# A change to a kernel

A Trainium2 kernel in raw Bass. Each change is traced through the code before it is run; then its result is given, and at the end why.

## The inputs

From the reference program:

~~~python
kernel_name = 'mk_conv_preact_d2_conv_nchw768_r2_ae757d'
~~~

The reference program's inputs, by name, type and shape:

~~~text
x: float32 [8, 384, 32, 32]
L0_conv_w_qkv: float32 [1152, 384]
L0_conv_w_proj: float32 [384, 384]
L0_conv_b_proj: float32 [384]
L1_conv_proj_w: float32 [384, 384, 3, 3]
L1_conv_proj_b: float32 [384]
L1_conv_off_w: float32 [18, 384, 3, 3]
L1_conv_off_b: float32 [18]
L1_conv_mask_w: float32 [9, 384, 3, 3]
L1_conv_mask_b: float32 [9]
L1_conv_gamma: float32 [384]
L1_conv_beta: float32 [384]
~~~

## The kernel

This version passes the check below. Parts that the changes do not touch are left out, as marked.

~~~python
import concourse.bass as bass
from concourse import mybir
from contextlib import ExitStack
import numpy as np
BATCH, CH, HW, PIX = 8, 384, 32, 1024
PART = 128
CT = CH // PART
HEADS, HD = 8, 48
PAIRS = HEADS // 2
HEAD_B = 64
PAIR_ROWS = HEAD_B + HD
GN_GROUPS = 32
GN_EPS, BN_EPS = 1e-5, 1e-5
TAPS, KX, KY = 9, 3, 3
MAX_OFF = HW // 4
NEAR_OFF = 3
OFF_CH = 3 * TAPS
LO_ROW, GRID_ROW = 32, 64
ONES_ROW = GRID_ROW + 2 * TAPS
HALF = 512
QT = PIX // PART
TILE_ROWS = HW // QT
VCOL = 2 * HD + 1
SCALE = HD ** -0.5
W_SCALE = 256.0
W_UN = 1.0 / W_SCALE
MAX_ROW, MAX_UNIT = HD, 16.0
PAD = HW + 2
MCOLS = (TILE_ROWS + 2 * MAX_OFF) * HW
STEPS = HEADS * QT
TAP_STEPS = TAPS * QT
def tap_segments(j, ky, reach=MAX_OFF):
    if (j, ky) == (0, 0):
        reach = MAX_OFF
    first = max(0, TILE_ROWS * j + 1 - ky - reach)
    last = min(HW - 1, TILE_ROWS * j + TILE_ROWS + reach - ky)
    lo, hi = first * HW, (last + 1) * HW
    segs = []
    if lo < HALF:
        segs.append((lo, min(hi, HALF)))
    if hi > HALF:
        segs.append((max(lo, HALF), hi))
    return segs
def made_segments(j, ky, reach=MAX_OFF):
    segs = tap_segments(j, ky, reach)
    if len(segs) == len(tap_segments(j, ky)):
        return segs
    (lo, hi), = segs
    mid = lo + (hi - lo) // HW // 2 * HW
    return [(lo, mid), (mid, hi)]
def pair_chunks(i):
    return [(("qk", i, w, h), "AD") for w in range(2) for h in range(2)] \
        + [(("max", i, n), "D") for n in range(4 * QT)] + [(("maxT", i), "A")]
def start_chunks():
    return [(("gn", 0), "D")] + [(("v", n), "AD") for n in range(QT)] + pair_chunks(0)
PREP_AT = {0: ("pos", 0), 1: ("pos", 1), 2: ("mask", 0), 3: ("mask", 1), 4: ("hx", 0), 5: ("hx", 1)}
PREP_READER = {"pos": "A", "mask": "D", "hx": "A"}
def start_at(step):
    names = [n for n, _ in start_chunks()]
    maxima = names[13:13 + 4 * QT]
    if step == 1:
        return names[0:1], []
    if 5 <= step < 9:
        n = 1 + 2 * (step - 5)
        return names[n:n + 1], names[n + 1:n + 2]
    if 9 <= step < 13:
        return names[step:step + 1], []
    if step >= 13:
        return maxima[4 * QT * (step - 13) // 11:4 * QT * (step - 12) // 11], []
    return [], []
STATS_AT = {0: (0, 1, 2, 3, 4, 5)}
RSTD_AT, SHIFT_AT = 1, 2
NORM_AT = {2: (0, 1), 3: (2,)}
SPLIT_AT = {3: (0,), 4: (1, 2)}
BIAS_AT = {14: (0,), 16: (1,), 18: (2,)}
def column_chunks(last):
    reader = dict(start_chunks())
    out = []
    for ky in range(KY):
        for j in range(QT):
            end = last and ky == KY - 1
            if not (end and j == QT - 1):
                nj, nky = (j + 1, ky) if j < QT - 1 else (0, (ky + 1) % KY)
                out += [(("hy", ky, j, n), "D") for n in range(len(tap_segments(nj, nky)))]
            if j in PREP_AT and not end:
                out.append((("prep", ky) + PREP_AT[j], PREP_READER[PREP_AT[j][0]]))
            ahead, after = start_at(ky * QT + j) if last else ([], [])
            out += [(n, reader[n]) for n in ahead]
            if not (end and j == QT - 1):
                out.append((("z", ky, j), "AD"))
            out += [(n, reader[n]) for n in after]
    if last:
        out.append((("maxT", 0), "A"))
    return out
START = start_chunks()
BEFORE_TAPS = sum((pair_chunks(i) for i in range(1, PAIRS)), []) \
    + [(("oT", t, h), "AD") for t in range(CT) for h in range(2)] \
    + [(("proj", t, h), "D") for t in range(CT) for h in range(2)] \
    + [(("gn", 1), "D")] + [(("conv", h), "A") for h in range(2)] + [(("comb",), "AD")] \
    + [(("first",) + PREP_AT[j], PREP_READER[PREP_AT[j][0]]) for j in range(4)] + [(("reach",), "D")] \
    + [(("first",) + PREP_AT[j], PREP_READER[PREP_AT[j][0]]) for j in range(4, 6)] \
    + [(("first", "hy"), "D"), (("first", "z"), "AD")]
COLUMN, LAST_COLUMN = column_chunks(False), column_chunks(True)
PER_BATCH = BEFORE_TAPS + (KX - 1) * COLUMN + LAST_COLUMN
if len(PER_BATCH) % 2:
    BEFORE_TAPS = [("pass", "")] + BEFORE_TAPS
    PER_BATCH = [("pass", "")] + PER_BATCH
if len(COLUMN) % 2 or len(tap_segments(0, 0)) != 1:
    raise ValueError("a column's chunks must pair up")
def reads(chunks, who):
    return sum(r != "" if who == "F" else who in r for _, r in chunks)
class Section:
    def __init__(self, chunks, ahead, before, batch=0, column=0):
        self.chunks, self.before, self.start = chunks, before, len(ahead)
        self.index = {n: g for g, (n, _) in enumerate(chunks)}
        self.base = {w: batch * reads(PER_BATCH, w) + column * reads(COLUMN, w) + reads(ahead, w) for w in "FAD"}
    def at(self, name, who):
        return self.base[who] + reads(self.chunks[:self.index[name] + 1], who)
    def bank(self, name):
        return (self.start + self.index[name]) % 2
    def replaced(self, name):
        g = self.index[name] - 2
        if g >= 0:
            return [(w, self.base[w] + reads(self.chunks[:g + 1], w)) for w in self.chunks[g][1]]
        if not self.before:
            return []
        after = self.before[len(self.before) + g + 1:]
        return [(w, self.base[w] - reads(after, w)) for w in self.before[g][1]]
def start_section():
    return Section(START, [], [])
def before_taps(b):
    return Section(BEFORE_TAPS, START, START[-2:], b)
def column_section(b, kx):
    return Section(COLUMN, START + BEFORE_TAPS, BEFORE_TAPS[-2:], b, kx)
def last_column(b):
    return Section(LAST_COLUMN, START + BEFORE_TAPS + (KX - 1) * COLUMN, COLUMN[-2:], b)
# ... lines 137 to 139 left out
POOL_STEPS = [s for s in range(STEPS) if s % 3 != 0]
DVE_STEPS = [s for s in range(STEPS) if s % 3 == 0]
NEXT_AT = [[] for _ in range(2 * QT)]
# ... lines 143 to 147 left out
TRANSPOSE_AT = {4: [("oT", 0, 0)], 5: [("oT", 0, 1)], 6: [("oT", 1, 0)], 7: [("oT", 1, 1)]}
def next_chunks(i, s16):
    if i + 1 == PAIRS:
        return TRANSPOSE_AT.get(s16, [])
    return [(n[0], i + 1) + n[1:] for n in NEXT_AT[s16]]
START_LINKS, BATCH_LINKS = 6, 20
PER_LINKS = START_LINKS + BATCH_LINKS
FIRST_SEGS = 1
COLUMN_SEGS = sum(n[0] == "hy" for n, _ in COLUMN)
PER_SEGS = FIRST_SEGS + (KX - 1) * COLUMN_SEGS + sum(n[0] == "hy" for n, _ in LAST_COLUMN)
PER_SAMPLED = TAP_STEPS + 1
PER_HATS, PER_SPLIT_HATS = 2 * TAPS, 2 * (TAPS - 1)
BOTH = HEAD_B + OFF_CH
def build(nc, x, wqk, wv, wp, wd, wc, bias_p, bias_c, bias_d, gamma, beta, c16, grid, c32, out, x1_d, y_d):
    fp32, fp16, bf16 = mybir.dt.float32, mybir.dt.float16, mybir.dt.bfloat16
    ALU, ACT, AX = mybir.AluOpType, mybir.ActivationFunctionType, mybir.AxisListType
    ctx = ExitStack()
    with ctx:
        def sb(name, shape, dt):
            return ctx.enter_context(nc.sbuf_tensor(name, shape, dt))
        def sem(name):
            return ctx.enter_context(nc.semaphore(name))
        X1 = sb("X1", [128, CT, PIX], fp32)
        XN = sb("XN", [128, CT, PIX], fp32)
        XA = sb("XA", [128, 2, CT, PIX], fp16)
        XB = sb("XB", [128, 2, CT, PIX], fp16)
        XP = sb("XP", [128, 2, CT, PAD, PAD], fp16)
        QS = sb("QS", [128, 2, 2, PIX], fp16)
        KS = sb("KS", [128, 2, 2, PIX], fp16)
        KL = sb("KL", [128, 2, 2, PIX], fp16)
        VS = sb("VS", [128, QT, HEADS, VCOL + 1], fp16)
        P32 = sb("P32", [128, 3, PIX], fp32)
        PL = sb("PL", [128, 3, PIX], fp16)
        TAPW = CT * CH
        WALL = sb("WALL", [128, (2 * TAPS + 2) * TAPW], fp16)
        WQK = sb("WQK", [128, 2, CT, 2 * PAIRS, PAIR_ROWS], fp16)
        WP = sb("WP", [128, 2, CT, CH], fp16)
        WC = sb("WC", [128, CT * TAPS, 2 * OFF_CH], fp16)
        SEL = sb("SEL", [128, 2 * TAPS + QT + 2, 128], fp16)
        C32 = sb("C32", [128, 128 + 128 + HEAD_B + 5], fp32)
        BIAS = sb("BIAS", [128, 4, CT], fp32)
        CBIAS = sb("CBIAS", [128, 2], fp32)
        MXP = sb("MXP", [128, 2 * QT, 2], fp32)
        MX = sb("MX", [128, 2 * QT], fp32)
        MR = sb("MR", [2 * QT, 128], fp16)
        ORS = sb("ORS", [128, QT], fp32)
        ST6 = sb("ST6", [128, 6, 6], fp32)
        MV = sb("MV", [128, 2], fp32)
        GM = sb("GM", [128, 8], fp32)
        BST = sb("BST", [128, CT, 2 * BATCH, 6], fp32)
        BMV = sb("BMV", [128, CT, 2], fp32)
        BSC = sb("BSC", [128, 4, CT], fp32)
        CV = P32[:, 0, :]
        POSS = sb("POSS", [128, PIX], fp16)
        RMX = sb("RMX", [128, 1], fp32)
        FAR = sb("FAR", [1, 2], mybir.dt.int32)
        FMX = sb("FMX", [1, 2], fp32)
        TV = P32
        H16 = PL[:, 0, :]
        HL = sb("HL", [128, 3, PIX], fp16)
        XPF = XP[:, :, :, :, :].rearrange("p a t h w -> p (a t h w)")[:, 0:2 * CT * PIX].bitcast(fp32)
        HX = XPF.rearrange("p (k n) -> p k n", k=3)
        YS = XPF.rearrange("p (t n) -> p t n", t=CT)
        M32 = sb("M32", [128, 2, MCOLS], fp32)
        CLIP, MSK = M32[0:BOTH, 0, 0:HALF], M32[0:BOTH, 1, 0:HALF]
        MHL = sb("MHL", [128, 2, 2, MCOLS], fp16)
        ZHL = PL[:, 1:3, :].rearrange("p a n -> p (a n)")[:, 0:4 * CH].rearrange("p (a b n) -> p a b n", a=2, b=2)
        WDH, WDL, WVO = 0, TAPS * TAPW, 2 * TAPS * TAPW
        SELP, SELM, SELY, SELX, ZERO = 0, TAPS, 2 * TAPS, 2 * TAPS + QT, 2 * TAPS + QT + 1
        IDENT, GMAT, CMB, COL = C32[:, 0:128], C32[:, 128:256], C32[:, 256:256 + HEAD_B], 256 + HEAD_B
        IS_POS, IS_MASK, NEG_POS, IS_LO, MHALF = [C32[:, COL + n:COL + n + 1] for n in range(5)]
        G = [ctx.enter_context(nc.psum_tensor(f"G{n}", [128, HALF], fp32)) for n in range(2)]
        R6 = ctx.enter_context(nc.psum_tensor("R6", [128, 6, HALF], fp32))
        ST = [R6[:, 2 * n:2 * n + 2, :].rearrange("p a n -> p (a n)") for n in range(2)]
        O = [R6[:, 4 + n, 0:QT * (HD + 1)].rearrange("p (q d) -> p q d", q=QT) for n in range(2)]
# ... lines 223 to 239 left out
        x_split = sem("x_split")
# ... lines 241 to 287 left out
        START_PIECES = CT + 1
# ... lines 289 to 291 left out
        def staged(n, k):
            src, cols, dst = pieces[n]
            s = stage[n % 3][:, 0:cols]
            if len(dst) == 2:
                return s.rearrange("p (m a d) -> p m a d", a=2, d=HD)[:, :, k, :]
            if dst[0][0].shape[1:] != s.shape[1:]:
                return s.rearrange("p (m d) -> p m d", d=OFF_CH)
            return s
        NP = len(pieces)
        ring = [X1[:, :, :].rearrange("p t n -> p (t n)"), XN[:, :, :].rearrange("p t n -> p (t n)"),
                XA[:, :, :, :].rearrange("p a t n -> p (a t n)").bitcast(fp32)]
        def YF(n):
            return WALL[:, (n % 3) * 2 * CT * PIX:(n % 3 + 1) * 2 * CT * PIX].bitcast(fp32)
        def XF(n):
            return ring[n % 3]
        ON = XN[:, :, :].rearrange("p t n -> p (t n)").rearrange("p (q c) -> p q c", q=QT)
        X1F, YSF = ring[0], YS[:, :, :].rearrange("p t n -> p (t n)")
        SELF = SEL[:, :, :].rearrange("p a n -> p (a n)")
        START_NAMES = [n for n, _ in START]
        def cols_of(h):
            return slice(h * HALF, (h + 1) * HALF)
        def high_view(s):
            return P32[:, s % 3, :].bitcast(bf16).rearrange("p (n two) -> p n two", two=2)[:, :, 1]
        def columns(n, first):
            return bass.ds(n + first, 128)
        def snapped(eng, sec):
            sec.base = {w: eng.snap(v) for w, v in sec.base.items()}
            return sec
        def next_step(ky, j):
            return (j + 1, ky) if j < QT - 1 else (0, (ky + 1) % KY)
        def by_reach(eng, far, taps):
            with eng.If(far < 1):
                taps(NEAR_OFF)
            with eng.Else():
                taps(MAX_OFF)
# ... lines 327 to 329 left out
            def load_x(b):
                sp.dma_start(X1F, x[bass.ds(b, 1), :, :].rearrange("a p n -> (a p) n")).then_inc(x_in, 16)
            def maxima_row(i):
                for hd in range(2):
                    sp.dma_start(QS[MAX_ROW:MAX_ROW + 1, i % 2, hd, :],
                                 MR[hd * QT:(hd + 1) * QT, :]).then_inc(maxrow_in, 16)
            def load_piece(n):
                if n >= 3:
                    sp.wait_ge(w_low, n - 2)
                sp.dma_start(stage[n % 3][:, 0:pieces[n][1]], pieces[n][0]).then_inc(stage_in[n % 3], 16)
# ... lines 340 to 357 left out
            def batch(b, next_x):
                sec = before_taps(b)
                for i in range(1, PAIRS):
                    sp.wait_ge(act_read, sec.at(("maxT", i), "A"))
                    maxima_row(i)
                sp.wait_ge(dve_read, sec.at(("proj", CT - 1, 1), "D"))
                sp.dma_start(x1_d[bass.ds(b, 1), :, :].rearrange("a p n -> (a p) n"), X1F).then_inc(x1_out, 16)
                sp.wait_ge(xn_ready, b * 6 + 6)
                sp.wait_ge(x1_out, b * 16 + 16)
                load_x(next_x)
                sp.wait_ge(act_read, last_column(b).at(("maxT", 0), "A"))
                maxima_row(0)
# ... lines 370 to 385 left out
        def _(pool):
            XPV = XP[:, :, :, :, :].rearrange("p a t h w -> p (a t) h w")
            def group_rstd(count):
                pool.wait_ge(gn_var, count)
                pool.tensor_tensor(GM[:, 4:5], GM[:, 3:4], MHALF, ALU.pow).then_inc(gn_rstd, 1)
# ... lines 391 to 403 left out
            with pool.Fori(0, BATCH) as b:
# ... lines 405 to 409 left out
                def hat_halves(h, buf, count, read_count):
                    v, low = TV[:, 1, cols_of(h)], H16[:, cols_of(h)]
                    pool.wait_ge(dve_read, read_count)
                    pool.tensor_tensor(low, v, IS_LO.to_broadcast([128, HALF]), ALU.mult).then_inc(hats_scaled, 1)
                    pool.wait_ge(hats_scaled, count)
                    pool.tensor_tensor(HL[:, buf, cols_of(h)], v, low, ALU.subtract).then_inc(hl_ready, 1)
                def split_m(buf, segs, count):
                    for n, (lo, hi) in enumerate(segs):
                        o = lo - segs[0][0]
                        pool.wait_ge(m_high, count + n)
                        pool.tensor_tensor(MHL[:, buf, 1, o:o + hi - lo], M32[:, buf, o:o + hi - lo],
                                           MHL[:, buf, 0, o:o + hi - lo], ALU.subtract).then_inc(m_low, 1)
# ... lines 422 to 424 left out
                def taps(sec, end, seg, hats_0, reach):
                    made = 0
                    for ky in range(KY):
                        for j in range(QT):
                            nj, nky = next_step(ky, j)
                            last_tap = end and ky == KY - 1
                            if not (last_tap and j == QT - 1):
                                segs = made_segments(nj, nky, reach)
                                split_m(nj % 2, segs, seg + (made + 1))
                                made += len(segs)
                            kind, h = PREP_AT.get(j, ("", 0))
                            if kind == "mask" and not last_tap:
                                hat_halves(h, (ky + 1) % KY, hats_0 + (2 * ky + h + 1),
                                           sec.at(("prep", ky, kind, h), "D"))
                            if end and ky * QT + j == RSTD_AT:
                                group_rstd(b * 2 + 3)
                def column(sec, kx, end):
                    sec = snapped(pool, sec)
                    seg = pool.snap(b * PER_SEGS + kx * COLUMN_SEGS + FIRST_SEGS)
                    hats_0 = pool.snap(b * PER_SPLIT_HATS + kx * (2 * KY))
                    by_reach(pool, far, lambda reach: taps(sec, end, seg, hats_0, reach))
                with pool.Fori(0, KX - 1) as kx:
                    column(column_section(b, kx), kx, False)
# ... lines 448 to 466 left out
        def _(act):
            def chunk(sec, name):
                act.wait_ge(chunk_full, sec.at(name, "F"))
                return G[sec.bank(name)]
            def split_piece(n):
                act.wait_ge(stage_in[n % 3], 16 * (n // 3 + 1))
                for k, (hi, lo) in enumerate(pieces[n][2]):
                    last = act.activation(hi, staged(n, k), ACT.Copy, scale=W_SCALE)
                last.then_inc(w_high, 1)
            def normalise(t):
                act.activation(XN[:, t, :], X1[:, t, :], ACT.Identity, bias=GM[:, 5:6],
                               scale=GM[:, 4:5]).then_inc(xn_ready, 1)
            def bias_residual(t, b):
                act.wait_ge(xn_ready, b * 6 + t + 1)
                act.activation(X1[:, t, :], X1[:, t, :], ACT.Identity, bias=BIAS[:, 0, t:t + 1]).then_inc(x_biased, 1)
            def read_chunk(name, sec, b):
                if name[0] == "v":
                    act.activation(VS[:, name[1], :, HD:2 * HD],
                                   chunk(sec, name)[:, 0:CH].rearrange("p (h d) -> p h d", d=HD),
                                   ACT.Copy, scale=W_UN).then_inc(act_read, 1)
                if name[0] == "qk":
                    _, i, w, h = name
                    ps = chunk(sec, name)
                    for hd in range(2):
                        r = hd * HEAD_B
                        last = act.activation((QS, KS)[w][r:r + HD, i % 2, hd, cols_of(h)], ps[r:r + HD, :],
                                              ACT.Copy, scale=W_UN)
                    last.then_inc(act_read, 1)
                if name[0] == "oT":
                    act.activation(XB[:, 0, name[1], cols_of(name[2])], chunk(sec, name)[:, :],
                                   ACT.Copy).then_inc(act_read, 1)
                if name[0] == "maxT":
                    ps = chunk(sec, name)
                    if not (isinstance(b, int) and b == 0 and name[1] == 0):
                        act.wait_ge(maxrow_in, b * 32 * PAIRS + 32 * name[1])
                    act.activation(MR[:, :], ps[0:2 * QT, 0:128], ACT.Copy,
                                   scale=-1.0 / MAX_UNIT).then_inc(act_read, 1)
# ... lines 504 to 519 left out
            with act.Fori(0, BATCH) as b:
                sec = before_taps(b)
                for s in range(STEPS):
# ... lines 523 to 527 left out
                    for name in next_chunks(i, s16):
                        read_chunk(name, sec, b)
                for h in range(2):
                    read_chunk(("oT", CT - 1, h), sec, b)
                act.wait_ge(gn_shift, b * 2 + 2)
                act.wait_ge(border_zero, b + 1)
# ... lines 534 to 547 left out
                def hats(ps, h, read_count):
                    d, v = TV[:, 0, cols_of(h)], TV[:, 1, cols_of(h)]
                    act.activation(d, ps[:, :], ACT.Abs, bias=NEG_POS).then_inc(act_read, 1)
                    act.wait_ge(act_read, read_count)
                    act.activation(v, d, ACT.Relu, bias=1.0, scale=-1.0).then_inc(hat_ready, 1)
# ... lines 553 to 565 left out
                def taps(sec, end, sampled_0, hats_0, reach):
                    for ky in range(KY):
                        for j in range(QT):
                            step = ky * QT + j
                            nj, nky = next_step(ky, j)
                            buf = nj % 2
                            last_tap = end and ky == KY - 1
                            if not (last_tap and j == QT - 1):
                                segs = made_segments(nj, nky, reach)
                                act.wait_ge(sampled, sampled_0 + step)
                                for n, (lo, hi) in enumerate(segs):
                                    o = lo - segs[0][0]
# ... lines 578 to 581 left out
                            if PREP_READER.get(kind) == "A" and not last_tap:
                                name = ("prep", ky, kind, h)
                                ps = chunk(sec, name)
                                if kind == "pos":
                                    if h == 0:
                                        act.wait_ge(hl_ready, hats_0 + (2 * ky + 2))
                                    hats(ps, h, sec.at(name, "A"))
                                else:
                                    act.activation(HX[:, (ky + 1) % KY, cols_of(h)], ps[:, :],
                                                   ACT.Copy).then_inc(act_read, 1)
                            ahead, after = start_at(step) if end else ([], [])
                            for name in ahead:
                                read_chunk(name, sec, b + 1)
                            if not (last_tap and j == QT - 1):
                                act.activation(ZHL[:, buf, 0, :], chunk(sec, ("z", ky, j))[:, 0:CH], ACT.Copy,
                                               scale=W_UN).then_inc(act_read, 1)
                            if end:
                                if step in NORM_AT and NORM_AT[step][0] == 0:
                                    act.wait_ge(gn_shift, b * 2 + 3)
                                for t in NORM_AT.get(step, ()):
                                    normalise(t)
                                for name in after:
                                    read_chunk(name, sec, b + 1)
                                for t in BIAS_AT.get(step, ()):
                                    bias_residual(t, b + 1)
                def column(sec, kx, end):
                    sec = snapped(act, sec)
                    sampled_0 = act.snap(b * PER_SAMPLED + kx * (KY * QT) + 1)
                    hats_0 = act.snap(b * PER_SPLIT_HATS + kx * (2 * KY))
                    by_reach(act, far, lambda reach: taps(sec, end, sampled_0, hats_0, reach))
                    return sec
                with act.Fori(0, KX - 1) as kx:
# ... lines 614 to 616 left out
                for t in range(CT):
                    act.activation(YS[:, t, HALF:PIX], R6[:, 2 * t + 1, :], ACT.Identity,
                                   bias=BIAS[:, 1, t:t + 1]).then_inc(y_act, 1)
                read_chunk(("maxT", 0), sec, b + 1)
                act.wait_ge(y_act, b * CT + CT)
                act.wait_ge(y_dve, b * CT + CT)
# ... lines 623 to 630 left out
        def _(dve):
            chained = [0, 0]
            def chain_from(base):
                chained[:] = [base, 0]
            def link(ins):
                chained[1] += 1
                ins.then_inc(dve_chain, 1)
                dve.wait_ge(dve_chain, chained[0] + chained[1])
            def expect(name, count):
                if chained[1] != count:
                    raise ValueError(f"{name} is {chained[1]}")
            def chunk(sec, name):
                dve.wait_ge(chunk_full, sec.at(name, "F"))
                return G[sec.bank(name)]
            def split_piece(n):
                dve.wait_ge(w_high, n + 1)
                for k, (hi, lo) in enumerate(pieces[n][2]):
                    last = dve.scalar_tensor_tensor(lo, staged(n, k), W_SCALE, hi, ALU.mult, ALU.subtract)
                last.then_inc(w_low, 1)
            def half_stats(n):
                t, h = divmod(n, 2)
                return dve.bn_stats(ST6[:, n, :], X1[:, t, cols_of(h)])
            def partition_stats(last):
                link(last)
                dve.memset(GM[:, 6:7], 0.0)
                link(dve.bn_aggr(MV[:, :], ST6[:, :, :].rearrange("p a s -> p (a s)")))
                dve.scalar_tensor_tensor(MV[:, 1:2], MV[:, 0:1], MV[:, 0:1], MV[:, 1:2],
                                         ALU.mult, ALU.add).then_inc(gn_stats, 1)
            def group_var(name, sec):
                dve.tensor_copy(GM[:, 0:2], chunk(sec, name)[:, 0:2]).then_inc(dve_read, 1)
                dve.wait_ge(dve_read, sec.at(name, "D"))
                link(dve.scalar_tensor_tensor(GM[:, 2:3], GM[:, 0:1], GM[:, 0:1], GM[:, 1:2],
                                              ALU.mult, ALU.subtract))
                dve.tensor_scalar(GM[:, 3:4], GM[:, 2:3], -1.0, GN_EPS, ALU.mult, ALU.add).then_inc(gn_var, 1)
            def group_shift(count):
                dve.wait_ge(gn_rstd, count)
                dve.scalar_tensor_tensor(GM[:, 5:6], GM[:, 0:1], -1.0, GM[:, 4:5],
                                         ALU.mult, ALU.mult).then_inc(gn_shift, 1)
            def split_x(tile, t, count):
                dve.wait_ge(xn_ready, count)
                link(dve.tensor_copy(tile[:, 0, t, :], XN[:, t, :]))
                dve.tensor_tensor(tile[:, 1, t, :], XN[:, t, :], tile[:, 0, t, :], ALU.subtract).then_inc(x_split, 1)
            def read_chunk(name, sec, b):
                if name[0] == "gn":
                    group_var(name, sec)
                if name[0] == "v":
                    ps = chunk(sec, name)
                    dve.wait_ge(act_read, sec.at(name, "A"))
                    dve.scalar_tensor_tensor(VS[:, name[1], :, 0:HD], ps[:, 0:CH].rearrange("p (h d) -> p h d", d=HD),
                                             W_UN, VS[:, name[1], :, HD:2 * HD],
                                             ALU.mult, ALU.subtract).then_inc(dve_read, 1)
                if name[0] == "qk":
                    _, i, w, h = name
                    ps = chunk(sec, name)
                    dve.wait_ge(act_read, sec.at(name, "A"))
                    def repeat_k():
                        for hd in range(2):
                            r = hd * HEAD_B
                            dve.tensor_copy(KS[HEAD_B - r:HEAD_B - r + HD, i % 2, hd, cols_of(h)],
                                            KS[r:r + HD, i % 2, hd, cols_of(h)])
                    if w == 1 and h == 1:
                        repeat_k()
                    for hd in range(2):
                        r = hd * HEAD_B
                        o = (HEAD_B - r, r)[w]
                        high, low = (QS, KS)[w], (QS, KL)[w]
                        last = dve.scalar_tensor_tensor(low[o:o + HD, i % 2, hd, cols_of(h)], ps[r:r + HD, :], W_UN,
                                                        high[r:r + HD, i % 2, hd, cols_of(h)], ALU.mult, ALU.subtract)
                    last.then_inc(dve_read, 1)
                    if w == 1 and h == 0:
                        repeat_k()
                if name[0] == "oT":
                    _, t, h = name
                    ps = chunk(sec, name)
                    dve.wait_ge(act_read, sec.at(name, "A"))
                    dve.tensor_tensor(XB[:, 1, t, cols_of(h)], ps[:, :], XB[:, 0, t, cols_of(h)],
                                      ALU.subtract).then_inc(dve_read, 1)
                if name[0] == "max":
                    n = name[2]
                    dve.reduce_max(MXP[:, n // 2, n % 2:n % 2 + 1], chunk(sec, name)[:, :], AX.X).then_inc(dve_read, 1)
                    if n == 4 * QT - 1:
                        dve.wait_ge(dve_read, sec.at(name, "D"))
                        dve.reduce_max(MX[:, :], MXP[:, :, :], AX.X).then_inc(max_ready, 1)
# ... lines 714 to 734 left out
            with dve.Fori(0, BATCH) as b:
# ... lines 736 to 768 left out
                for t in range(CT):
                    split_x(XB, t, b * 6 + 3 + t + 1)
                    dve.wait_ge(x_split, b * 6 + 3 + t + 1)
                    dve.tensor_copy(XP[:, 1, t, 1:HW + 1, 1:HW + 1],
                                    XB[:, 1, t, :].rearrange("p (h w) -> p h w", w=HW)).then_inc(xpl_ready, 1)
# ... lines 774 to 786 left out
                def mask_hats(ps, h, hat_count):
                    v = TV[:, 1, cols_of(h)]
                    dve.wait_ge(hat_ready, hat_count)
                    dve.tensor_tensor(v, ps[:, :], v, ALU.mult).then_inc(dve_read, 1)
                def split_z(buf, name, sec):
                    dve.wait_ge(act_read, sec.at(name, "A"))
                    dve.scalar_tensor_tensor(ZHL[:, buf, 1, :], G[sec.bank(name)][:, 0:CH], W_UN, ZHL[:, buf, 0, :],
                                             ALU.mult, ALU.subtract).then_inc(dve_read, 1)
# ... lines 795 to 814 left out
                def taps(sec, end, seg, hats_0, links_0, reach):
                    chain_from(links_0)
                    before, made = 0, 0
                    for ky in range(KY):
                        for j in range(QT):
                            step = ky * QT + j
                            nj, nky = next_step(ky, j)
                            buf = nj % 2
                            last_tap = end and ky == KY - 1
                            if not (last_tap and j == QT - 1):
                                if j == QT - 1:
# ... lines 826 to 833 left out
                                                      chunk(sec, ("hy", ky, j, n))[:, 0:hi - lo],
                                                      HX[:, nky, lo:hi], ALU.mult).then_inc(dve_read, 1)
                            kind, h = PREP_AT.get(j, ("", 0))
                            if PREP_READER.get(kind) == "D" and not last_tap:
                                name = ("prep", ky, kind, h)
                                mask_hats(chunk(sec, name), h, hats_0 + (2 * ky + h + 1))
                            ahead, after = start_at(step) if end else ([], [])
                            for name in ahead:
                                read_chunk(name, sec, b + 1)
                            if not (last_tap and j == QT - 1):
                                split_z(buf, ("z", ky, j), sec)
                            if end:
                                if step == 0:
                                    dve.wait_ge(x_in, b * 16 + 32)
                                for n in STATS_AT.get(step, ()):
                                    last = half_stats(n)
                                    if n == 5:
                                        partition_stats(last)
                                if step == SHIFT_AT:
                                    group_shift(b * 2 + 3)
                                for t in SPLIT_AT.get(step, ()):
                                    split_x(XA, t, b * 6 + 6 + t + 1)
                                for name in after:
                                    read_chunk(name, sec, b + 1)
                def column(sec, kx, end):
                    sec = snapped(dve, sec)
                    seg = dve.snap(b * PER_SEGS + kx * COLUMN_SEGS + FIRST_SEGS)
                    hats_0 = dve.snap(b * PER_HATS + kx * (2 * KY) + 2)
                    links_0 = dve.snap(b * PER_LINKS + (START_LINKS + BATCH_LINKS))
                    by_reach(dve, far, lambda reach: taps(sec, end, seg, hats_0, links_0, reach))
                with dve.Fori(0, KX - 1) as kx:
                    column(column_section(b, kx), kx, False)
# ... lines 866 to 894 left out
        def _(pe):
            def bank(sec, name):
                for w, count in sec.replaced(name):
                    pe.wait_ge(count_of[w], count)
                return G[sec.bank(name)]
            def products(out, operands):
                for n, (l, r) in enumerate(operands):
                    last = pe.matmul(out, l, r, start=(n == 0), stop=(n == len(operands) - 1))
                return last
            def group_mean(name, sec, count):
                pe.wait_ge(gn_stats, count)
                pe.matmul(bank(sec, name)[:, 0:2], GMAT, MV[:, :], start=True, stop=True).then_inc(chunk_full, 1)
            def z_products(out, j, high, low):
                products(out[:, 0:CH],
                         [(XB[:, xp_, t, j * 128:(j + 1) * 128], (high, low)[wp_](t))
                          for t in range(CT) for xp_, wp_ in ((0, 0), (0, 1), (1, 0))]).then_inc(chunk_full, 1)
            def fill_chunk(name, sec, b):
                if name[0] == "gn":
                    group_mean(name, sec, b * 2 + 1)
                if name[0] == "v":
                    n = name[1]
                    if n == 0:
                        pe.wait_ge(x_split, b * 6 + 3)
                    v_w = [WALL[:, WVO + a * TAPW:WVO + (a + 1) * TAPW].rearrange("p (t c) -> p t c", t=CT)
                           for a in range(2)]
                    products(bank(sec, name)[:, 0:CH],
                             [(XA[:, xp_, t, n * 128:(n + 1) * 128], v_w[wp_][:, t, :])
                              for t in range(CT) for xp_, wp_ in ((0, 0), (0, 1), (1, 0))]).then_inc(chunk_full, 1)
                if name[0] == "qk":
                    _, i, w, h = name
                    products(bank(sec, name)[0:PAIR_ROWS, :],
                             [(WQK[:, wp_, t, 2 * i + w, :], XA[:, xp_, t, cols_of(h)])
                              for t in range(CT) for wp_, xp_ in ((0, 0), (0, 1), (1, 0))]).then_inc(chunk_full, 1)
                if name[0] == "max":
                    _, i, n = name
                    hd, q, h = n // (2 * QT), n // 2 % QT, n % 2
                    if n == 0:
                        pe.wait_ge(dve_read, sec.at(("qk", i, 1, 1), "D"))
                    pe.matmul(bank(sec, name)[:, :], QS[0:PAIR_ROWS, i % 2, hd, q * 128:(q + 1) * 128],
                              KS[0:PAIR_ROWS, i % 2, hd, cols_of(h)], start=True, stop=True).then_inc(chunk_full, 1)
                if name[0] == "oT":
                    _, t, h = name
                    if h == 0:
                        pe.wait_ge(o_norm, b * HEADS + ((t + 1) * 128 + HD - 1) // HD)
                    out = bank(sec, name)
                    for q in range(4):
                        last = pe.transpose(out[:, q * 128:(q + 1) * 128], ON[:, 4 * h + q, t * 128:(t + 1) * 128],
                                            IDENT)
                    last.then_inc(chunk_full, 1)
                if name[0] == "maxT":
                    pe.wait_ge(max_ready, b * PAIRS + name[1] + 1)
                    pe.transpose(bank(sec, name)[0:2 * QT, 0:128], MX[:, :], IDENT).then_inc(chunk_full, 1)
# ... lines 947 to 951 left out
            for name in START_NAMES:
                fill_chunk(name, sec, 0)
            pe.wait_ge(w_low, NP)
            with pe.Fori(0, BATCH) as b:
                sec = before_taps(b)
                def pv(s, first, count):
                    head, kt = divmod(s, QT)
                    if first == 0:
                        if s in POOL_STEPS:
                            pe.wait_ge(p_low_pool, b * len(POOL_STEPS) + POOL_STEPS.index(s) + 1)
                        else:
                            pe.wait_ge(p_low_dve, b * len(DVE_STEPS) + DVE_STEPS.index(s) + 1)
                        if kt == 0 and head > 1:
# ... lines 965 to 1047 left out
                pe.matmul(bank(sec, ("first", "hy"))[:, 0:hi - lo], SEL[:, SELY, :], HL[:, 0, lo:hi],
                          start=True, stop=True).then_inc(chunk_full, 1)
                z_products(bank(sec, ("first", "z")), 0, lambda t: WALL[:, WDH + t * CH:WDH + (t + 1) * CH],
                           lambda t: WALL[:, WDL + t * CH:WDL + (t + 1) * CH])
                far = pe.value_load(FAR[0:1, 0:1])
                def taps(sec, kx, end, seg, hats_0, reach):
                    made = 0
                    z_high, z_low = sec.base["A"], sec.base["D"]
                    for ky in range(KY):
                        for j in range(QT):
                            step = ky * QT + j
                            nj, nky = next_step(ky, j)
                            buf = j % 2
                            last_tap = end and ky == KY - 1
                            has_next = not (last_tap and j == QT - 1)
                            now = tap_segments(j, ky, reach)
                            segs = made_segments(nj, nky, reach) if has_next else []
                            def y_hats(n):
                                lo, hi = segs[n]
                                pe.matmul(bank(sec, ("hy", ky, j, n))[:, 0:hi - lo], SEL[:, SELY + nj, :],
                                          HL[:, nky, lo:hi], start=True, stop=True).then_inc(chunk_full, 1)
                            def sample(z_part, m_part, tiles=range(CT)):
                                for t in tiles:
                                    for lo, hi in now:
                                        o = lo - now[0][0]
                                        bk = 2 * t + lo // HALF
                                        last = pe.matmul(R6[:, bk, lo % HALF:lo % HALF + hi - lo],
                                                         ZHL[:, buf, z_part, t * 128:(t + 1) * 128],
                                                         MHL[:, buf, m_part, o:o + hi - lo],
                                                         start=False, stop=False, skip_group_check=True)
                                return last
                            def prepare():
                                kind, h = PREP_AT[j]
                                if kind == "hx":
                                    pe.wait_ge(hl_ready, hats_0 + (2 * ky + h + 1))
                                    lhs, rhs = SEL[:, SELX, :], HL[:, (ky + 1) % KY, cols_of(h)]
                                else:
                                    sel = (SELP if kind == "pos" else SELM) + ky + 1
                                    lhs, rhs = SELF[:, bass.ds(kx * (KY * 128) + sel * 128, 128)], POSS[:, cols_of(h)]
                                pe.matmul(bank(sec, ("prep", ky, kind, h))[:, :], lhs, rhs,
                                          start=True, stop=True).then_inc(chunk_full, 1)
                            if j == QT - 1 and has_next:
                                pe.wait_ge(hl_ready, hats_0 + (2 * ky + 2))
                            if segs:
                                y_hats(0)
                            pe.wait_ge(m_high, seg + made)
                            pe.wait_ge(act_read, z_high)
                            sample(0, 0)
                            ahead, after = start_at(step) if end else ([], [])
                            fills = [lambda: y_hats(1)] if len(segs) == 2 else []
                            if j in PREP_AT and not last_tap:
                                fills.append(prepare)
                            fills += [lambda name=name: fill_chunk(name, sec, b + 1) for name in ahead]
                            between = [2] if len(fills) == 2 else [1, 1]
                            low_done = 0
                            for n, fill in enumerate(fills):
                                fill()
                                if n < len(fills) - 1 and n < len(between):
                                    if low_done == 0:
                                        pe.wait_ge(m_low, seg + made)
# ... lines 1108 to 1110 left out
                            if has_next:
                                name = ("z", ky, j)
                                tap = kx * (KY * TAPW) + (ky + (j == QT - 1)) * TAPW
                                z_products(bank(sec, name), nj,
                                           lambda t: WALL[:, bass.ds(tap + (WDH + t * CH), CH)],
                                           lambda t: WALL[:, bass.ds(tap + (WDL + t * CH), CH)])
                                z_high, z_low = sec.at(name, "A"), sec.at(name, "D")
                            if low_done == 0:
                                pe.wait_ge(m_low, seg + made)
                            sample(0, 1, range(low_done, CT))
                            pe.wait_ge(dve_read, z_before)
                            last = sample(1, 0)
                            last.then_inc(sampled, 1)
                            for name in after:
                                fill_chunk(name, sec, b + 1)
                            made += len(segs)
                def column(sec, kx, end):
                    sec = snapped(pe, sec)
                    seg = pe.snap(b * PER_SEGS + kx * COLUMN_SEGS + FIRST_SEGS)
                    hats_0 = pe.snap(b * PER_SPLIT_HATS + kx * (2 * KY) + 2)
                    by_reach(pe, far, lambda reach: taps(sec, kx, end, seg, hats_0, reach))
                    return sec
                with pe.Fori(0, KX - 1) as kx:
                    column(column_section(b, kx), kx, False)
                sec = column(last_column(b), KX - 1, True)
                fill_chunk(("maxT", 0), sec, b + 1)
                pe.wait_ge(y_act, b * CT + CT)
                pe.wait_ge(y_dve, b * CT + CT)
def shape_constants():
# ... lines 1140 to 1155 left out
    for i in range(TAPS):
        kx, ky = divmod(i, KY)
        grid[i] = (np.arange(HW) - 1 + ky)[:, None]
        grid[TAPS + i] = (np.arange(HW) - 1 + kx)[None, :]
# ... lines 1160 to 1174 left out
def kernel(x, L0_conv_w_qkv, L0_conv_w_proj, L0_conv_b_proj, L1_conv_proj_w, L1_conv_proj_b, L1_conv_off_w,
# ... lines 1176 to 1179 left out
    qkv = np.asarray(L0_conv_w_qkv).reshape(3, PAIRS, 2, HD, PART, CT)
    per_channel = lambda a: np.asarray(a).reshape(PART, CT)
    off = np.asarray(L1_conv_off_w).reshape(3, 3, 2, CH, 3, 3).transpose(2, 1, 0, 3, 4, 5).reshape(2 * TAPS, CH, 3, 3)
    mask = np.asarray(L1_conv_mask_w).reshape(3, 3, CH, 3, 3).transpose(1, 0, 2, 3, 4).reshape(TAPS, CH, 3, 3)
# ... lines 1184 to 1205 left out
    args = [nc.dram_tensor(k, v.shape, mybir.dt.from_np(v.dtype), kind="ExternalInput").ap() for k, v in arrays.items()]
    shape = [BATCH, PART, CT * PIX]
    out = nc.dram_tensor("out", shape, mybir.dt.float32, kind="ExternalOutput").ap()
    x1_d = nc.dram_tensor("x1_scratch", shape, mybir.dt.float32, kind="Internal").ap()
    y_d = nc.dram_tensor("y_scratch", shape, mybir.dt.float32, kind="Internal").ap()
# ... lines 1211 to 1214 left out
~~~

## The check

Each version is built for the chip and then run in the instruction-level simulator with its race detector on. The run must end, and the outputs must be finite and agree with the reference within bounds. A version can fail by a data race, a semaphore race, a deadlock, NaN or inf, wrong values, a read of memory that it has not written, or a refusal by the build. The simulator fills memory that was never written with NaN and refuses most reads of bytes that still belong to an earlier tile.

## Change 1, to the kernel above

~~~diff
--- before.py
+++ after.py
@@ -48,33 +48,29 @@
     (lo, hi), = segs
     mid = lo + (hi - lo) // HW // 2 * HW
     return [(lo, mid), (mid, hi)]
+STATS_AT = {0: (0, 1, 2), 1: (3, 4, 5)}
+GROUPS_AT, SHIFT_AT = 2, 3
+NORM_AT = {3: (0,), 4: (1, 2)}
+SPLIT_AT = {4: (0,), 5: (1,), 6: (2,)}
+QK_AT, MAX_AT = 7, 11
+BIAS_AT = {14: (0,), 16: (1,), 18: (2,)}
 def pair_chunks(i):
     return [(("qk", i, w, h), "AD") for w in range(2) for h in range(2)] \
         + [(("max", i, n), "D") for n in range(4 * QT)] + [(("maxT", i), "A")]
+def start_at(step):
+    if step == GROUPS_AT:
+        return [(("gn", 0), "D")]
+    if QK_AT <= step < MAX_AT:
+        return pair_chunks(0)[step - QK_AT:step - QK_AT + 1]
+    if step >= MAX_AT:
+        n, steps, maxima = step - MAX_AT, KY * QT - MAX_AT, pair_chunks(0)[4:-1]
+        return maxima[4 * QT * n // steps:4 * QT * (n + 1) // steps] + ([(("v", n), "AD")] if n < QT else [])
+    return []
 def start_chunks():
-    return [(("gn", 0), "D")] + [(("v", n), "AD") for n in range(QT)] + pair_chunks(0)
+    return sum((start_at(step) for step in range(KY * QT)), []) + pair_chunks(0)[-1:]
 PREP_AT = {0: ("pos", 0), 1: ("pos", 1), 2: ("mask", 0), 3: ("mask", 1), 4: ("hx", 0), 5: ("hx", 1)}
 PREP_READER = {"pos": "A", "mask": "D", "hx": "A"}
-def start_at(step):
-    names = [n for n, _ in start_chunks()]
-    maxima = names[13:13 + 4 * QT]
-    if step == 1:
-        return names[0:1], []
-    if 5 <= step < 9:
-        n = 1 + 2 * (step - 5)
-        return names[n:n + 1], names[n + 1:n + 2]
-    if 9 <= step < 13:
-        return names[step:step + 1], []
-    if step >= 13:
-        return maxima[4 * QT * (step - 13) // 11:4 * QT * (step - 12) // 11], []
-    return [], []
-STATS_AT = {0: (0, 1, 2, 3, 4, 5)}
-RSTD_AT, SHIFT_AT = 1, 2
-NORM_AT = {2: (0, 1), 3: (2,)}
-SPLIT_AT = {3: (0,), 4: (1, 2)}
-BIAS_AT = {14: (0,), 16: (1,), 18: (2,)}
 def column_chunks(last):
-    reader = dict(start_chunks())
     out = []
     for ky in range(KY):
         for j in range(QT):
@@ -84,11 +80,10 @@
                 out += [(("hy", ky, j, n), "D") for n in range(len(tap_segments(nj, nky)))]
             if j in PREP_AT and not end:
                 out.append((("prep", ky) + PREP_AT[j], PREP_READER[PREP_AT[j][0]]))
-            ahead, after = start_at(ky * QT + j) if last else ([], [])
-            out += [(n, reader[n]) for n in ahead]
+            if last:
+                out += start_at(ky * QT + j)
             if not (end and j == QT - 1):
                 out.append((("z", ky, j), "AD"))
-            out += [(n, reader[n]) for n in after]
     if last:
         out.append((("maxT", 0), "A"))
     return out
@@ -436,7 +431,7 @@
                             if kind == "mask" and not last_tap:
                                 hat_halves(h, (ky + 1) % KY, hats_0 + (2 * ky + h + 1),
                                            sec.at(("prep", ky, kind, h), "D"))
-                            if end and ky * QT + j == RSTD_AT:
+                            if end and ky * QT + j == GROUPS_AT:
                                 group_rstd(b * 2 + 3)
                 def column(sec, kx, end):
                     sec = snapped(pool, sec)
@@ -589,8 +584,7 @@
                                 else:
                                     act.activation(HX[:, (ky + 1) % KY, cols_of(h)], ps[:, :],
                                                    ACT.Copy).then_inc(act_read, 1)
-                            ahead, after = start_at(step) if end else ([], [])
-                            for name in ahead:
+                            for name, _ in start_at(step) if end else []:
                                 read_chunk(name, sec, b + 1)
                             if not (last_tap and j == QT - 1):
                                 act.activation(ZHL[:, buf, 0, :], chunk(sec, ("z", ky, j))[:, 0:CH], ACT.Copy,
@@ -600,8 +594,6 @@
                                     act.wait_ge(gn_shift, b * 2 + 3)
                                 for t in NORM_AT.get(step, ()):
                                     normalise(t)
-                                for name in after:
-                                    read_chunk(name, sec, b + 1)
                                 for t in BIAS_AT.get(step, ()):
                                     bias_residual(t, b + 1)
                 def column(sec, kx, end):
@@ -837,8 +829,7 @@
                             if PREP_READER.get(kind) == "D" and not last_tap:
                                 name = ("prep", ky, kind, h)
                                 mask_hats(chunk(sec, name), h, hats_0 + (2 * ky + h + 1))
-                            ahead, after = start_at(step) if end else ([], [])
-                            for name in ahead:
+                            for name, _ in start_at(step) if end else []:
                                 read_chunk(name, sec, b + 1)
                             if not (last_tap and j == QT - 1):
                                 split_z(buf, ("z", ky, j), sec)
@@ -853,8 +844,6 @@
                                     group_shift(b * 2 + 3)
                                 for t in SPLIT_AT.get(step, ()):
                                     split_x(XA, t, b * 6 + 6 + t + 1)
-                                for name in after:
-                                    read_chunk(name, sec, b + 1)
                 def column(sec, kx, end):
                     sec = snapped(dve, sec)
                     seg = dve.snap(b * PER_SEGS + kx * COLUMN_SEGS + FIRST_SEGS)
@@ -913,8 +902,6 @@
                     group_mean(name, sec, b * 2 + 1)
                 if name[0] == "v":
                     n = name[1]
-                    if n == 0:
-                        pe.wait_ge(x_split, b * 6 + 3)
                     v_w = [WALL[:, WVO + a * TAPW:WVO + (a + 1) * TAPW].rearrange("p (t c) -> p t c", t=CT)
                            for a in range(2)]
                     products(bank(sec, name)[:, 0:CH],
@@ -922,6 +909,8 @@
                               for t in range(CT) for xp_, wp_ in ((0, 0), (0, 1), (1, 0))]).then_inc(chunk_full, 1)
                 if name[0] == "qk":
                     _, i, w, h = name
+                    if (i, w, h) == (0, 0, 0):
+                        pe.wait_ge(x_split, b * 6 + 3)
                     products(bank(sec, name)[0:PAIR_ROWS, :],
                              [(WQK[:, wp_, t, 2 * i + w, :], XA[:, xp_, t, cols_of(h)])
                               for t in range(CT) for wp_, xp_ in ((0, 0), (0, 1), (1, 0))]).then_inc(chunk_full, 1)
@@ -1093,11 +1082,10 @@
                             pe.wait_ge(m_high, seg + made)
                             pe.wait_ge(act_read, z_high)
                             sample(0, 0)
-                            ahead, after = start_at(step) if end else ([], [])
                             fills = [lambda: y_hats(1)] if len(segs) == 2 else []
                             if j in PREP_AT and not last_tap:
                                 fills.append(prepare)
-                            fills += [lambda name=name: fill_chunk(name, sec, b + 1) for name in ahead]
+                            fills += [lambda name=name: fill_chunk(name, sec, b + 1) for name, _ in (start_at(step) if end else [])]
                             between = [2] if len(fills) == 2 else [1, 1]
                             low_done = 0
                             for n, fill in enumerate(fills):
@@ -1121,8 +1109,6 @@
                             pe.wait_ge(dve_read, z_before)
                             last = sample(1, 0)
                             last.then_inc(sampled, 1)
-                            for name in after:
-                                fill_chunk(name, sec, b + 1)
                             made += len(segs)
                 def column(sec, kx, end):
                     sec = snapped(pe, sec)
~~~

### Trace

1. Hunks, in order.
   - Constants: `STATS_AT`, `SHIFT_AT`, `NORM_AT` and `SPLIT_AT` move; `RSTD_AT` goes and `GROUPS_AT` comes. These touch ST6, MV, GM, XN, XA.
   - `start_at` now returns (name, reader) pairs, and `start_chunks` is built from it. Order becomes gn, qk, then maxima mixed with v. G banks and all counts of chunk_full, act_read and dve_read depend on it.
   - `column_chunks`: start chunks sit between prep and z; the `after` group goes.
   - Pool: `group_rstd` moves from step 1 to step 2.
   - ACT and DVE: one read loop before z; the `after` loops go.
   - PE: the x_split wait moves from v 0 to qk(0,0,0); the fills use the new list; the `after` fills go.

2. Chunk count. Step 2 gives 1 chunk and steps 7..10 give 4. At steps 11..23 `steps` = 13, so the slices are 32n//13 to 32(n+1)//13: 0:2 at n=0, 14:17 at n=6 (32*6//13=14, 32*7//13=17), 29:32 at n=12. They cover 32 maxima without gap. v 0..7 fall at steps 11..18. The sum is 45, plus maxT for 46. The old list had 1+8+4+32+1 = 46, so the parity of PER_BATCH and every batch base stay as they were. COLUMN has no start chunks and is unchanged.

3. Does `replaced` still name the right neighbours at section ends? START ends in ("max",0,31) "D" and ("maxT",0) "A". LAST_COLUMN at step 23 has no hy and no z, so it also ends in max 31, maxT. `before_taps` takes `START[-2:]`, which matches both predecessors.

4. Do the four orders agree? The list gives hy, prep, start, z.
   - PE runs `y_hats(0)`, then fills [y_hats(1), prepare, start...], then `z_products`.
   - DVE reads hy, mask prep, the start loop, then `split_z`. ACT reads pos/hx prep, the start loop, then z.
   - At step 11 (ky=1, j=3): hy, mask 1, max 0, max 1, v 0, z. ACT takes v 0 then z; DVE takes hy, mask, max 0, max 1, v 0, z. All agree.
   - At step 23: max 29, 30, 31 on PE and DVE, then maxT after the column on PE and ACT. These agree too.

5. Group norm chain for b+1. DVE step 0 waits x_in and runs stats 0,1,2; step 1 runs 3,4,5 and `partition_stats`, which links the last one and increments gn_stats. PE at step 2 waits gn_stats (b+1)*2+1. Could DVE be stuck before that increment? Its step 1 needs PE's hy and z of step 1, filled earlier on the PE queue. DVE then reads gn at step 2 after mask 0 and increments gn_var. Pool at step 2 first passes `hat_halves`, whose mask read precedes gn on DVE, then waits gn_var and raises gn_rstd. DVE waits for that at step 3 after its `split_z`. ACT waits gn_shift at step 3 after its own z, and DVE's `split_z` needs only that z. No cycle appears.

6. Link counts. `partition_stats` makes 2, `group_var` 1, three `split_x` 3: still 6 = START_LINKS. Each link is awaited with the running count in either reach branch.
   ST6 entries 0..2 are now written one step before the link. The chain increment sits on bn_stats 5, later on the same DVE queue, which is strict FIFO as the Trainium skill's TensorE page states. The Trainium skill's VectorE page warns that FIFO alone does not make written data visible; here a semaphore on the last writer is awaited before `bn_aggr`, and that page names a semaphore as one of the remedies.

7. Normalise and split. ACT step 3 writes XN t=0, step 4 writes t=1,2. DVE `split_x` at steps 4, 5, 6 waits xn_ready b*6+7, +8, +9. The normalise for each is at the same or an earlier step and waits for nothing beyond gn_shift. `bias_residual` at 14 to 18 still waits xn_ready, and X1's DVE reads ended before gn_shift.

8. The moved x_split wait. Who reads XA first now? qk(0,0,0), at step 7. It waits (b+1)*6+3 = b*6+9, and `split_x(XA, 2)` at DVE step 6 raises exactly that. PE reaches step 7 only after issuing step 6's z, which is the last that DVE step 6 needs from PE. Every v chunk follows on the PE queue after this wait, so v needs none of its own. At the initial start the count is 3, and START_NAMES has qk(0,0,0) second, right after gn.

9. Weights at the initial start. `fill_chunk` has no w_low wait of its own and the loop body is only the call, so any wait for WQK and WVO lies ahead of the loop, in lines left out (947 to 951). The old loop held the same v and qk products, so reordering inside it needs no other weights.

10. Is anything lost because v no longer comes before qk? Previously max 0's wait on dve_read at qk(0,1,1) also covered v's reads. Now v 7 comes at step 18, index after it. The next batch's `pv` reads VS. After v 7, PE fills z, hy and maxima; each `bank` call waits for the readers of the chunk two back. The chunk two places after v 7 waits for v 7's A and D reads. In START, maxima 19 or later follow v 7 likewise. DVE's v read itself waits act_read, so VS high and low are both covered before any attention product.

11. max 0 needs QS, KS. `pe.wait_ge(dve_read, sec.at(("qk", i, 1, 1), "D"))` at step 11 names a DVE read at step 10; `repeat_k` for h=0 lies ahead of it and for h=1 runs before its increment. QS and KS slot 0 were last read by pair 2 of batch b; the new writes wait chunk_full from later matmuls, and matmuls complete in program order.

12. VS overwrite. ACT writes VS for v 0 after chunk_full at step 11, far past the last `pv` on the PE queue. Overlap with P32, HX or M32 is not visible: start chunks write only VS, QS, KS, KL, MXP, MX, MR and GM.

13. Bank reuse with a mixed reader. At step 11, v 0 replaces max 0 and waits D; z replaces max 1 and waits D; the following hy replaces v 0 and waits A and D. ACT reads v 0 with no wait on PE later than v 0, so nothing circles.

14. The `between` logic. Step 13 has up to y_hats(1), prepare, three starts or so, and v. The loop interleaves at most two low samples (`n < len(between)`), leaving `range(low_done, CT)` non-empty. The update lines 1108 to 1110 are left out; the old fills also reached four or five entries. Step 23 has three fills, as `1,1` expects.

15. Final max. max 31 at step 23: DVE waits its own dve_read, then writes MX and raises max_ready. PE's maxT waits that count (b+1)*PAIRS+1. SP waits on maxT by name, with an unchanged total.

16. Left-out uses: the initial ACT and DVE loops over START_NAMES (504 to 519, 714 to 734) and any use of `RSTD_AT` elsewhere are not printed and carry no verdict. Operand shapes, memory sizes and arithmetic do not change.

17. Weighing. No printed line yields a fault. The riskiest new access is `pv` reading VS after v has moved behind qk; `for w, count in sec.replaced(name)` on the chunks after v 7 closes it. Next is XA at qk(0,0,0), closed by the moved `pe.wait_ge(x_split, b * 6 + 3)`. The forecast is a pass, with the remainder resting on the unprinted start code.

Verdict before the run: it passes the check (chance of passing: 88 in 100).

### Result

The version passed the check.

## Why change 1 passed

A near version read memory that it had not written, or went out of bounds:

~~~text
RuntimeError: Attempt to read data for sbuf tensor XA (id: 8) accessed memory that's uninitialized
~~~

From that version to this one:

~~~diff
--- before.py
+++ after.py
@@ -903,6 +903,4 @@
                 if name[0] == "v":
                     n = name[1]
-                    if n == 0:
-                        pe.wait_ge(x_split, b * 6 + 3)
                     v_w = [WALL[:, WVO + a * TAPW:WVO + (a + 1) * TAPW].rearrange("p (t c) -> p t c", t=CT)
                            for a in range(2)]
@@ -912,4 +910,6 @@
                 if name[0] == "qk":
                     _, i, w, h = name
+                    if (i, w, h) == (0, 0, 0):
+                        pe.wait_ge(x_split, b * 6 + 3)
                     products(bank(sec, name)[0:PAIR_ROWS, :],
                              [(WQK[:, wp_, t, 2 * i + w, :], XA[:, xp_, t, cols_of(h)])
~~~

The change reverses which product reads `XA` first. In the old list the `v` chunks came before `qk`. In the new one, `qk` starts at step 7 and `v` at step 11, and in `START` the chunk ("qk", 0, 0, 0) comes second, right after `gn`.

The operand `XA[:, xp_, t, cols_of(h)]` is written by `split_x(XA, t, ...)` on the Vector engine. Only `pe.wait_ge(x_split, b * 6 + 3)` orders the tensor engine behind it. The version moves this wait under `if (i, w, h) == (0, 0, 0):`. In the loop it is called with b + 1 and asks for b * 6 + 9, which is what the `split_x` of t = 2 at step 6 raises. Later `v` products follow on the same queue, so they need no second wait.

The near version differs only in leaving that wait under `if n == 0:` in the `v` branch. There the `qk` products come ahead of any wait on `x_split`, and the run stopped with "sbuf tensor XA (id: 8) accessed memory that's uninitialized". The message names no instruction; likely it is the first `qk` product of the `START_NAMES` loop.

The deciding rule, that a reader on another engine needs a semaphore wait before its first read, comes from the code and the message.

The trace in hindsight. The forecast was right. Step 8 decided it: it asked who reads `XA` first now and matched b*6+9 to the last `split_x`. The near version's run bears that step out.

Two side counts in step 14 are false. It says "the old fills also reached four or five entries". The old list peaked at four, for example step 17 with `y_hats(1)` and three maxima; five was never reached. Step 14 also gives step 13 a `y_hats(1)`, but `tap_segments(6, 1)` yields one segment, so there is none. The new list peaks at five, for example at step 13: `prepare`, three maxima and `v` 2. Nothing depends on it.

Steps 9, 14 and 16 rested partly on left-out lines: the weight waits before the start loop, the lines after the `m_low` wait, and the initial reader loops. The pass settles these for the simulator only; on the chip they are not run.

To carry over. When a reordering changes which consumer reads a buffer first, check that the wait on its producer moves to the new first reader, with the right count both in the initial fill and in the loop's prefetch of the next batch.
